# A change to a kernel

A Trainium2 kernel in Tile for eight cores. Each change is traced through the code before it is run; then its result is given, and at the end why.

## The inputs

From the reference program:

~~~python
kernel_name = 'mk_macaron_d1_jaxref_r8_d9d753'
~~~

The reference program's inputs, by name, type and shape, before any split over the cores:

~~~text
L0_attn_x: bfloat16 [32, 256, 128]
L0_attn_Wq: bfloat16 [128, 128]
L0_attn_Wk: bfloat16 [128, 128]
L0_attn_Wv: bfloat16 [128, 128]
L0_attn_Wo: bfloat16 [128, 128]
L0_attn_bo: bfloat16 [128]
L0_ffn_ln1_g: bfloat16 [128]
L0_ffn_ln1_b: bfloat16 [128]
L0_ffn_Wqkv: bfloat16 [128, 384]
L0_ffn_Wproj: bfloat16 [128, 128]
L0_ffn_ln2_g: bfloat16 [128]
L0_ffn_ln2_b: bfloat16 [128]
L0_ffn_Wgate: bfloat16 [128, 8]
L0_ffn_W1: bfloat16 [8, 128, 512]
L0_ffn_b1: bfloat16 [8, 512]
L0_ffn_W2: bfloat16 [8, 512, 128]
L0_ffn_b2: bfloat16 [8, 128]
~~~

## The kernel

This version passes the check below. Lines that stand in the diff are not repeated here, as marked.

~~~python
import math
import ml_dtypes
import numpy as np
import concourse.bass as bass
from concourse import mybir
from concourse.kernels.custom_comms.mesh import tile_mesh_allgather_device
dt = mybir.dt
AF = mybir.ActivationFunctionType
ALU = mybir.AluOpType
AX = mybir.AxisListType
F32, F16, BF16 = dt.float32, dt.float16, dt.bfloat16
GROUP = [list(range(8))]
EPS = 1e-5
CAPACITY = 2048.0
def input_shard_spec():
# ... lines 16 to 42 stand in the diff
    out = outs[0]
    PS = bass.MemoryType.PSUM
    cf_d = nc.inline_tensor(_f32_consts(), name="cf32")
    cb_d = nc.inline_tensor(_bf16_consts(), name="cbf16")
# ... lines 47 to 65 stand in the diff
            nc.sync.dma_start(out=xin[j][:], in_=xd[:, 4 * j : 4 * j + 4, :])
        rows = cp.tile([36, 128], BF16, name="rows")
        for i, k in enumerate(["L0_ffn_ln1_g", "L0_ffn_ln1_b", "L0_ffn_ln2_g", "L0_ffn_ln2_b"]):
            nc.sync.dma_start(out=rows[32 + i : 33 + i, :], in_=ins[k][:].rearrange("(o d) -> o d", o=1))
# ... lines 70 to 82 stand in the diff
        wg = cp.tile([128, 8], BF16, name="wg")
# ... lines 84 to 91 stand in the diff
        for i, k in enumerate(["L0_attn_Wq", "L0_attn_Wk", "L0_attn_Wv", "L0_attn_Wo"]):
            nc.sync.dma_start(out=wa[:, i, :], in_=ins[k][:, :])
        w1 = cp.tile([128, 8, 512], BF16, name="w1")
        w2 = cp.tile([128, 8, 4, 128], BF16, name="w2")
        def load_experts():
            for e in range(0, 8, 2):
                nc.sync.dma_start(
                    out=w1[:, e : e + 2, :], in_=ins["L0_ffn_W1"][e : e + 2, :, :].rearrange("e d f -> d e f")
                )
                nc.sync.dma_start(
                    out=w2[:, e : e + 2, :, :],
                    in_=ins["L0_ffn_W2"][e : e + 2, :, :].rearrange("e (c f) d -> f e c d", f=128),
# ... lines 104 to 138 stand in the diff
        V.tensor_copy(cols[:], prow[:])
# ... lines 140 to 153 stand in the diff
        order = mybir.DependencyInfo(mybir.DependencyClass.NoSync, mybir.DependencyReason.DATA)
        table = {"exp": None, "gelu": None}
        def act(kind, *args, **kw):
            ins_ = S.activation(*args, **kw)
            other = table["gelu" if kind == "exp" else "exp"]
            if other is not None:
                tc.add_manual_dep(ins_.ins, other.ins.name, order, reason="one activation table at a time")
            table[kind] = ins_
        def stats(src):
            st = mp.tile([128, 4, 6], F32, tag="bst", name="bst")
            mv = mp.tile([128, 4, 2], F32, tag="mv", name="mv")
            for t in range(4):
                V.bn_stats(st[:, t, :], src[:, t, :])
                V.bn_aggr(mv[:, t, :], st[:, t, :])
            ve = mp.tile([128, 4], F32, tag="ve", name="ve")
            V.tensor_scalar(out=ve[:], in0=mv[:, :, 1], scalar1=EPS, scalar2=None, op0=ALU.add)
            r = mp.tile([128, 4], F32, tag="r", name="r")
            G.tensor_tensor(out=r[:], in0=ve[:], in1=nhalf[:, 0:4], op=ALU.pow)
            return mv, r
        def normalize(dst, src, mv, r):
            for t in range(4):
                V.tensor_scalar(
                    out=dst[:, t, :], in0=src[:, t, :], scalar1=mv[:, t, 0:1], scalar2=r[:, t : t + 1],
                    op0=ALU.subtract, op1=ALU.mult,
                )
        def transposed(src, gcol, bcol, j):
            d16 = sp.tile([128, 512], F16, name=f"h16_{j}")
            dlo = sp.tile([128, 512], F16, name=f"hlo_{j}")
# ... lines 182 to 188 stand in the diff
                S.copy(d32[:], p[:])
            V.tensor_copy(d16[:], d32[:])
            G.tensor_tensor(out=dlo[:], in0=d32[:], in1=d16[:], op=ALU.subtract)
            return d16, dlo
# ... lines 193 to 362 stand in the diff
        bc = lambda a: a.rearrange("p (t o) -> p t o", o=1).to_broadcast([128, 4, 8])
        ew = expw.rearrange("p (o e) -> p o e", o=1).to_broadcast([128, 4, 8])
        def route(j, h16, hlo):
            pg = psm.tile([128, 4, 8], F32, tag="m", name="pg")
            for t in range(4):
                ts_ = slice(128 * t, 128 * t + 128)
                T.matmul(pg[:, t, :], h16[:, ts_], wg[:], start=True, stop=False)
                T.matmul(pg[:, t, :], hlo[:, ts_], wg[:], start=False, stop=True)
            lg = tl("lg")
            V.tensor_copy(lg[:], pg[:])
            mx1 = mp.tile([128, 4], F32, tag="mx1", name="mx1")
            V.tensor_reduce(out=mx1[:], in_=lg[:], axis=AX.X, op=ALU.max)
            ex = tl("ex")
            V.tensor_tensor(out=ex[:], in0=lg[:], in1=bc(mx1[:]), op=ALU.subtract)
            ee = tl("ee")
            act("exp", ee[:], ex[:], AF.Exp)
            sm = mp.tile([128, 4], F32, tag="sm", name="sm")
            V.tensor_reduce(out=sm[:], in_=ee[:], axis=AX.X, op=ALU.add)
            rs_ = mp.tile([128, 4], F32, tag="rs_", name="rs_")
            V.reciprocal(rs_[:], sm[:])
            def onehot(src, mxv, tag):
                w = tl(tag + "w")
                V.tensor_tensor(out=w[:], in0=src, in1=bc(mxv), op=ALU.is_equal)
                V.tensor_tensor(out=w[:], in0=w[:], in1=ew, op=ALU.mult)
                wm = mp.tile([128, 4], F32, tag=tag + "m", name=tag + "m")
                V.tensor_reduce(out=wm[:], in_=w[:], axis=AX.X, op=ALU.max)
                oh = tl(tag + "o")
                V.tensor_tensor(out=oh[:], in0=w[:], in1=bc(wm[:]), op=ALU.is_equal)
                return oh
            oh1 = onehot(lg[:], mx1[:], "o1")
            l2 = tl("l2")
            V.scalar_tensor_tensor(out=l2[:], in0=oh1[:], scalar=-3e38, in1=lg[:], op0=ALU.mult, op1=ALU.add)
            mx2 = mp.tile([128, 4], F32, tag="mx2", name="mx2")
            V.tensor_reduce(out=mx2[:], in_=l2[:], axis=AX.X, op=ALU.max)
            oh2 = onehot(l2[:], mx2[:], "o2")
            mkb = mp.tile([128, 4, 8], BF16, tag=f"mkb{j}", name="mkb")
            V.tensor_tensor(out=mkb[:], in0=oh1[:], in1=oh2[:], op=ALU.add)
            ge = mp.tile([128, 4, 8], F32, tag=f"ge{j}", name="ge")
            V.tensor_tensor(out=ge[:], in0=ee[:], in1=bc(rs_[:]), op=ALU.mult)
            V.tensor_tensor(out=ge[:], in0=ge[:], in1=mkb[:], op=ALU.mult)
            return ge, mkb
        def drop_over_capacity(ge, mkb):
            tot = psm.tile([128, 8], F32, tag="m", name="tot")
            for t in range(8):
                T.matmul(tot[:], oneb, mkb[t // 4][:, t % 4, :], start=t == 0, stop=t == 7)
            mine = mp.tile([128, 8], F32, tag="mine", name="mine")
            V.tensor_copy(mine[:], tot[:])
            every = mp.tile([128, 8, 8], F32, tag="every", name="every")
            tile_mesh_allgather_device(tc, every[:], mine[:], "R p f -> S p R f", replica_groups=GROUP)
            pcs = []
            for j in range(2):
                pc = psm.tile([128, 4, 8], F32, tag="m", name="pc")
                T.matmul(pc[:], trib, mkb[j][:], start=True, stop=False)
                for d in range(1, 4):
                    T.matmul(pc[:, d:4, :], oneb, mkb[j][:, 0 : 4 - d, :], start=False, stop=j == 0 and d == 3)
                if j:
                    for t in range(4):
                        T.matmul(
                            pc[:], oneb, mkb[0][:, t : t + 1, :].to_broadcast([128, 4, 8]), start=False, stop=t == 3
                        )
                cn = mp.tile([128, 4, 8], F32, tag=f"cn{j}", name="cn")
                V.tensor_copy(cn[:], pc[:])
                pcs.append(cn)
            wev = mp.tile([128, 8, 8], F32, tag="wev", name="wev")
            V.tensor_tensor(out=wev[:], in0=every[:], in1=rkm[:].rearrange("p (r e) -> p r e", r=8), op=ALU.mult)
            off = mp.tile([128, 8], F32, tag="off", name="off")
            V.tensor_reduce(out=off[:], in_=wev[:].rearrange("p r e -> p e r"), axis=AX.X, op=ALU.add)
            lim = mp.tile([128, 1, 8], F32, tag="lim", name="lim")
            V.tensor_scalar(out=lim[:, 0, :], in0=off[:], scalar1=-1.0, scalar2=CAPACITY, op0=ALU.mult, op1=ALU.add)
            for j in range(2):
                keep = tl("keep")
# ... lines 434 to 439 stand in the diff
                    ph = pst.tile([128, 512], F32, tag="st", name="ph")
                    T.matmul(ph[:], w1[:, e, 128 * c : 128 * c + 128], h16[:], start=True, stop=True)
# ... lines 442 to 450 stand in the diff
                        op0=ALU.mult, op1=ALU.add,
                    )
        def ffn(finish):
            xn = [sp.tile([128, 4, 128], F32, name=f"xn{j}") for j in range(2)]
            ge, mkb, h2 = {}, {}, {}
            def prep(j):
                mv, r1 = stats(x[j])
                r2 = mp.tile([128, 4], F32, tag="r2", name="r2")
                V.tensor_tensor(out=r2[:], in0=r1[:], in1=r1[:], op=ALU.mult)
                V.tensor_tensor(out=r2[:], in0=r2[:], in1=mv[:, :, 1], op=ALU.mult)
                V.tensor_scalar(out=r2[:], in0=r2[:], scalar1=EPS, scalar2=None, op0=ALU.add)
                r3 = mp.tile([128, 4], F32, tag="r3", name="r3")
                G.tensor_tensor(out=r3[:], in0=r2[:], in1=nhalf[:, 0:4], op=ALU.pow)
                r12 = mp.tile([128, 4], F32, tag="r12", name="r12")
                V.tensor_tensor(out=r12[:], in0=r1[:], in1=r3[:], op=ALU.mult)
                xh = wp.tile([128, 4, 128], F32, tag="xh", name="xh")
                normalize(xh, x[j], mv, r12)
                h = transposed(xh, g1c, be1c, j)
                normalize(xn[j], x[j], mv, r1)
                return h
            def emit(b, py):
                j, bb = divmod(b, 2)
                xs = xn[j][:, 2 * bb : 2 * bb + 2, :]
                V.tensor_tensor(out=xs, in0=xs, in1=py[:], op=ALU.add)
                if bb == 1:
                    mv2, rr = stats(xn[j])
                    xh = wp.tile([128, 4, 128], F32, tag="xh", name="xh")
                    normalize(xh, xn[j], mv2, rr)
                    h2[j] = transposed(xh, g2c, be2c, j)
                    ge[j], mkb[j] = route(j, *h2[j])
            attention(prep, True, wproj[:], None, emit)
            drop_over_capacity(ge, mkb)
            for j in range(2):
                experts(j, h2[j][0], xn[j], ge[j])
                finish(j, xn[j])
        def finish_first(j, xn):
            V.scalar_tensor_tensor(out=x[j][:], in0=xn[:], scalar=0.5, in1=x[j][:], op0=ALU.mult, op1=ALU.add)
        load_experts()
        ffn(finish_first)
        def prep_mid(j):
            mv, r1 = stats(x[j])
            xh = wp.tile([128, 4, 128], F32, tag="xh", name="xh")
            normalize(xh, x[j], mv, r1)
            return transposed(xh, None, None, j)
        def emit_mid(b, py):
            j, bb = divmod(b, 2)
            xs = x[j][:, 2 * bb : 2 * bb + 2, :]
            V.tensor_tensor(out=xs, in0=xs, in1=py[:], op=ALU.add)
        attention(prep_mid, False, wa[:, 3, :], bo[0:1, :], emit_mid)
        od = out[:, :, :].rearrange("(r b) (q p) d -> p r (b q) d", r=8, p=128)
        def finish_last(j, xn):
            xo = sp.tile([128, 512], BF16, name=f"xo{j}")
# ... lines 503 to 510 stand in the diff
                    out=od[:, r, 4 * j : 4 * j + 4, :], in_=gat[:, r, :].rearrange("p (t d) -> p t d", t=4)
                )
        ffn(finish_last)
~~~

## The check

Each version is built for the chip and then run in the instruction-level simulator with its race detector on. The run must end, and the outputs must be finite and agree with the reference within bounds. A version can fail by a data race, a semaphore race, a deadlock, NaN or inf, wrong values, a read of memory that it has not written, or a refusal by the build. The simulator fills memory that was never written with NaN and refuses most reads of bytes that still belong to an earlier tile. Tile gives a tile its slot at its first write; tiles of one tag take their slots in the order in which the code first writes them, while other ready work may be reordered; a deadlock over slots is found when the kernel is built. The race detector takes semaphore waits and drains, with what follows from them, as order. Queue order serves between TensorE's matmuls and transposes, except in the row-tile case below; on another engine it does not order a compute instruction's write after an earlier compute instruction's read, whatever the distance. It also counts as data races, when nothing orders them, two engines on one PSUM bank and 32-partition quadrant, reads included; two matmuls from different row tiles of one tiling mode into one bank and quadrant; and two Pool instructions in which different Q7 cores both read or both write the same 16 partitions, the cores being counted from each operand's start partition. A wait on an engine's compute instruction covers its earlier compute instructions. Most reads of SBUF or PSUM bytes last written under another tensor's name are refused, padding included.

## Change 1, to the kernel above

~~~diff
--- before.py
+++ after.py
@@ -16,27 +16,32 @@
     return {"L0_attn_x": (("core_a", "core_b", "hbm"), None, None)}
 def _f32_consts():
     p = np.arange(128)
-    i = p % 8
-    f = i % 4
+    f = (p % 64) // 8 % 4
     inv = (1.0 / 10000.0 ** (np.arange(0, 8, 2, dtype=np.float32) / np.float32(8.0))).astype(np.float32)
     ang = np.arange(256, dtype=np.float32)[None, :] * inv[f][:, None]
     cos, sin = np.cos(ang), np.sin(ang)
     sc = np.float32(1.0 / math.sqrt(8.0))
     ident = np.eye(128, dtype=np.float32)
-    rowmask = ((p[:, None] % 32) // 8 == np.arange(4)[None, :]).astype(np.float32)
     expw = np.tile(8.0 - np.arange(8, dtype=np.float32), (128, 1))
-    return np.concatenate([cos * sc, sin * sc, cos, sin, ident, rowmask, expw], axis=1).astype(np.float32)
+    return np.concatenate([cos * sc, sin * sc, cos, sin, ident, expw], axis=1).astype(np.float32)
 def _bf16_consts():
     p = np.arange(128)
     ident = np.eye(128)
-    diag = np.where(p[None, :] <= p[:, None], 0.0, -1e30)
     tri = (p[:, None] <= p[None, :]).astype(np.float64)
     ones = np.ones((128, 128))
-    return np.concatenate([ident, np.tile(diag, (1, 4)), tri, ones, np.tile(diag.T, (1, 4))], axis=1).astype(ml_dtypes.bfloat16)
-def _ksel():
-    return (
-        np.eye(32, 4, dtype=np.float16)[:, None, :, None] * np.ones((1, 1, 1, 512), dtype=np.float16)
-    )
+    return np.concatenate([ident, tri, ones], axis=1).astype(ml_dtypes.bfloat16)
+BIG = 60000.0
+def _f16_consts():
+    sel = np.zeros((128, 4, 2, 64))
+    for hp in range(2):
+        sel[48 + hp, :, hp, :] = 1.0
+    r = np.arange(64)
+    sel[64:, :, :] = BIG * np.eye(64)[:, None, None, :]
+    tq = np.zeros((128, 64))
+    tk = np.zeros((128, 64))
+    tq[64:] = -BIG * (r[None, :] < r[:, None])
+    tk[64:] = -BIG * (r[None, :] > r[:, None])
+    return np.concatenate([sel.reshape(128, 512), tq, tk], axis=1).astype(np.float16)
 def kernel(tc, ins, outs):
     nc = tc.nc
     V, S, G, T = nc.vector, nc.scalar, nc.gpsimd, nc.tensor
@@ -47,19 +52,22 @@
     rk_d = nc.inline_tensor(
         np.repeat((np.arange(8)[None, :] < np.arange(8)[:, None]).astype(np.float32), 8, axis=1), name="rkmask"
     )
-    ks_d = nc.inline_tensor(_ksel(), name="kselc")
+    ch_d = nc.inline_tensor(_f16_consts(), name="cf16")
     with (
         tc.tile_pool(name="const", bufs=1) as cp,
         tc.tile_pool(name="state", bufs=1) as sp,
         tc.tile_pool(name="work", bufs=2) as wp,
-        tc.tile_pool(name="small", bufs=3) as mp,
-        tc.tile_pool(name="pp", bufs=4) as pp,
+        tc.tile_pool(name="work1", bufs=1) as w1p,
+        tc.tile_pool(name="small", bufs=2) as mp,
         tc.tile_pool(name="psm", bufs=2, space=PS) as psm,
         tc.tile_pool(name="pst", bufs=3, space=PS) as pst,
-        tc.tile_pool(name="psx", bufs=3, space=PS) as psx,
+        tc.tile_pool(name="psx", bufs=2, space=PS) as psx,
+        tc.tile_pool(name="pso", bufs=1, space=PS) as pso,
     ):
-        cb = cp.tile([128, 128 * 11], BF16, name="cb")
+        cb = cp.tile([128, 128 * 3], BF16, name="cb")
         nc.scalar.dma_start(out=cb[:], in_=cb_d[:, :])
+        ch = cp.tile([128, 640], F16, name="ch")
+        nc.scalar.dma_start(out=ch[:], in_=ch_d[:, :])
         xin = [cp.tile([128, 4, 128], BF16, name=f"xin{j}") for j in range(2)]
         xd = ins["L0_attn_x"][:, :, :].rearrange("b (q p) d -> p (b q) d", p=128)
         for j in range(2):
@@ -70,13 +78,13 @@
         nc.sync.dma_start(out=rows[0:32, :], in_=ins["L0_ffn_b1"][:, :].rearrange("e (c f) -> (e c) f", f=128))
         wqkv = cp.tile([128, 384], BF16, name="wqkv")
         nc.scalar.dma_start(out=wqkv[:], in_=ins["L0_ffn_Wqkv"][:, :])
-        cf = cp.tile([128, 1024 + 128 + 4 + 8], F32, name="cf")
+        cf = cp.tile([128, 1024 + 128 + 8], F32, name="cf")
         nc.scalar.dma_start(out=cf[:, 1024:], in_=cf_d[:, 1024:])
         nc.scalar.dma_start(out=cf[:, 0:1024], in_=cf_d[:, 0:1024])
-        qst = [cp.tile([128, 4, 512], F16, name=f"qst{j}") for j in range(2)]
-        kst = [cp.tile([128, 4, 4, 512], F16, name=f"kst{j}") for j in range(2)]
-        for j in range(2):
-            nc.sync.dma_start(out=kst[j][96:128, :, :, :], in_=ks_d[:, :, :, :].to_broadcast([32, 4, 4, 512]))
+        qd = [cp.tile([128, 2, 8, 512], F16, name=f"qd{j}") for j in range(2)]
+        kz = [cp.tile([128, 8, 8, 2, 64], F16, name=f"kz{j}") for j in range(2)]
+        kd = [cp.tile([128, 2, 8, 512], F16, name="kd")] * 2
+        qz = [cp.tile([128, 8, 8, 2, 64], F16, name="qz")] * 2
         wa = cp.tile([128, 4, 128], BF16, name="wa")
         wproj = cp.tile([128, 128], BF16, name="wproj")
         nc.sync.dma_start(out=wproj[:], in_=ins["L0_ffn_Wproj"][:, :])
@@ -84,8 +92,10 @@
         nc.sync.dma_start(out=wg[:], in_=ins["L0_ffn_Wgate"][:, :])
         bo = cp.tile([1, 128], BF16, name="bo")
         nc.sync.dma_start(out=bo[:], in_=ins["L0_attn_bo"][:].rearrange("(o d) -> o d", o=1))
-        b2 = cp.tile([1, 8 * 128], BF16, name="b2")
-        nc.sync.dma_start(out=b2[:], in_=ins["L0_ffn_b2"][:, :].rearrange("e d -> (e d)").rearrange("(o d) -> o d", o=1))
+        b2 = cp.tile([32, 4, 128], BF16, name="b2")
+        G.memset(b2[:], 0.0)
+        for t in range(4):
+            nc.sync.dma_start(out=b2[8 * t : 8 * t + 8, t, :], in_=ins["L0_ffn_b2"][:, :])
         pid = nc.sync.partition_id()
         rkm = cp.tile([128, 64], F32, name="rkm")
         nc.sync.dma_start(out=rkm[:], in_=rk_d[bass.ds(pid, 1), :].to_broadcast([128, 64]))
@@ -104,35 +114,37 @@
                 )
         cosq, sinq, cosk, sink = (cf[:, 256 * i : 256 * (i + 1)] for i in range(4))
         id32 = cf[:, 1024:1152]
-        rowmask = cf[:, 1152:1156]
-        expw = cf[:, 1156:1164]
+        expw = cf[:, 1152:1160]
         idb = cb[:, 0:128]
-        mask4 = cb[:, 128:640]
-        trib = cb[:, 640:768]
-        oneb = cb[:, 768:896]
-        maskT4 = cb[:, 896:1408]
+        trib = cb[:, 128:256]
+        oneb = cb[:, 256:384]
         for i in range(24):
-            warm = psx.tile([128, 512], F32, tag="mx", name="warm")
-            T.matmul(warm[:], idb, mask4, start=True, stop=True)
+            warm = psx.tile([128, 384], F32, tag="mx", name="warm")
+            T.matmul(warm[:], idb, cb[:], start=True, stop=True)
+        zsel = ch[:, 0:512].rearrange("p (o c) -> p o c", o=1).to_broadcast([128, 16, 512])
         for j in range(2):
-            z = kst[j][0:96, :, :, :].rearrange("p a b t -> p (a b t)").bitcast(F32)
-            if j == 0:
-                V.memset(z[:, 0:2560], 0.0)
-                G.memset(z[:, 2560:4096], 0.0)
-            else:
-                G.memset(z, 0.0)
-            G.memset(qst[j][96:128, :, :].rearrange("p a t -> p (a t)").bitcast(F32), 0.0)
+            e_ = V if j == 0 else G
+            for d, c0 in ((kd[j], 576), (qd[j], 512))[j:]:
+                m = ch[:, c0 : c0 + 64].rearrange("p (o c) -> p o c", o=1).to_broadcast([128, 64, 64])
+                e_.tensor_copy(d[:, 0, :, :].rearrange("p a (b t) -> p (a b) t", t=64), m)
+                e_.memset(d[:, 1, :, :].rearrange("p a t -> p (a t)").bitcast(F32), 0.0)
+            for d in (qz[j], kz[j])[j:]:
+                dd = d[:].rearrange("p a b h t -> p (a b h t)").rearrange("p (u c) -> p u c", c=512)
+                (V.tensor_copy if j == 0 else S.copy)(dd, zsel)
         id16 = cp.tile([128, 128], F16, name="id16")
         V.tensor_copy(id16[:], idb)
         nhalf = cp.tile([128, 8], F32, name="nhalf")
         V.memset(nhalf[:], -0.5)
-        nm16 = [cp.tile([128, 2, 4, 32], F16, name=f"nm16_{i}") for i in range(2)]
-        for t_ in nm16:
-            V.memset(t_[:], 0.0)
-        scr = [nc.dram_tensor(f"scr{i}", [4, 128, 512], F16) for i in range(6)]
-        vaug = [cp.tile([128, 4, 16, 9], F16, name=f"vaug{j}") for j in range(2)]
+        scr = [nc.dram_tensor(f"scr{i}", [2, 2, 3, 8, 8, 512], F16) for i in range(6)]
+        mscr = [nc.dram_tensor(f"mscr{i}", [2, 8, 4, 64], F16) for i in range(12)]
+        vz = [cp.tile([128, 2, 4, 8, 18], F16, name=f"vz{j}") for j in range(2)]
         for j in range(2):
-            V.memset(vaug[j][:], 1.0)
+            G.memset(vz[j][:].rearrange("p a b c d -> p (a b c d)").bitcast(F32), 0.0)
+            for hp in range(2):
+                G.memset(vz[j][64 * hp : 64 * hp + 64, :, :, :, 9 * hp + 8 : 9 * hp + 9], 1.0)
+        prob = [cp.tile([128, 6 * 512], F16, name=f"prob{i}") for i in range(3)]
+        for t_ in prob:
+            G.memset(t_[:, 2048:3072].bitcast(F32), 0.0)
         prow = psm.tile([128, 36], BF16, tag="m", name="prow")
         T.transpose(prow[:], rows[:], idb[0:36, 0:36])
         cols = cp.tile([128, 36], F32, name="cols")
@@ -140,14 +152,25 @@
         b1c = cols[:, 0:32].rearrange("p (e c) -> p e c", e=8)
         g1c, be1c, g2c, be2c = (cols[:, 32 + i : 33 + i] for i in range(4))
         wv4 = wqkv[:].rearrange("p (h s i) -> p h s i", s=3, i=8)
+        perm = lambda a: a.rearrange("p (h i c) -> p h i c", h=2, i=8)
         wqr = cp.tile([128, 4, 128], BF16, name="wqr")
         wvf = cp.tile([128, 128], BF16, name="wvf")
+        wap = cp.tile([128, 2, 128], BF16, name="wap")
         V.tensor_copy(wvf[:].rearrange("p (h i) -> p h i", i=8), wv4[:, :, 2, :])
+        wv5 = wqkv[:].rearrange("p (c h s i) -> p s h i c", h=2, s=3, i=8)
         for j in range(2):
-            V.tensor_copy(wqr[:, 2 * j, :].rearrange("p (h i) -> p h i", i=8), wv4[:, :, j, :])
-            r = wqr[:, 2 * j + 1, :].rearrange("p (h i) -> p h i", i=8)
-            V.tensor_scalar(out=r[:, :, 0:4], in0=wv4[:, :, j, 4:8], scalar1=-1.0, scalar2=None, op0=ALU.mult)
-            V.tensor_copy(r[:, :, 4:8], wv4[:, :, j, 0:4])
+            r = perm(wqr[:, 2 * j + 1, :])
+            for hp in range(2):
+                V.tensor_copy(perm(wqr[:, 2 * j, :])[:, hp, :, :], wv5[:, j, hp, :, :])
+                V.tensor_scalar(
+                    out=r[:, hp, 0:4, :], in0=wv5[:, j, hp, 4:8, :], scalar1=-1.0, scalar2=None, op0=ALU.mult
+                )
+                V.tensor_copy(r[:, hp, 4:8, :], wv5[:, j, hp, 0:4, :])
+        for j in range(2):
+            for hp in range(2):
+                G.tensor_copy(
+                    perm(wap[:, j, :])[:, hp, :, :], wa[:, j, :].rearrange("p (c h i) -> p h i c", h=2, i=8)[:, hp, :, :]
+                )
         x = [sp.tile([128, 4, 128], F32, name=f"x{j}") for j in range(2)]
         for j in range(2):
             V.tensor_copy(x[j][:], xin[j][:])
@@ -182,7 +205,7 @@
             p = psm.tile([128, 512], F32, tag="m", name="ptr")
             for t in range(4):
                 T.transpose(p[:, 128 * t : 128 * t + 128], src[:, t, :], id32)
-            d32 = wp.tile([128, 512], F32, tag="d32", name="d32")
+            d32 = w1p.tile([128, 512], F32, tag="d32", name="d32")
             if gcol is not None:
                 S.activation(d32[:], p[:], AF.Identity, bias=bcol, scale=gcol)
             else:
@@ -193,170 +216,229 @@
         layer = [0]
         SC = 1.0 / math.sqrt(8.0)
         def project(j, h16, hlo, rope):
-            hl = wp.tile([128, 4, 512], F16, tag="hl", name="hl")
-            for w in range(2):
+            hl = wp.tile([128, 6, 512], F16, tag="hl", name="hl")
+            sd = scr[2 * layer[0] + j]
+            for w in (1, 0):
                 p = psm.tile([128, 512], F32, tag="m", name="pq")
-                wt = wqr[:, 2 * w, :] if rope else wa[:, w, :]
+                wt = wqr[:, 2 * w, :] if rope else wap[:, w, :]
                 T.matmul(p[:], wt, h16[:], start=True, stop=False)
                 T.matmul(p[:], wt, hlo[:], start=False, stop=True)
-                hi = hl[:, 2 * w, :]
+                hi = hl[:, 3 * w, :]
+                lo = hl[:, 4 if w else 2, :]
                 if rope:
                     cs = (cosq, cosk)[w].rearrange("p (o s) -> p o s", o=1).to_broadcast([128, 2, 256])
                     sn = (sinq, sink)[w].rearrange("p (o s) -> p o s", o=1).to_broadcast([128, 2, 256])
                     p2 = psm.tile([128, 512], F32, tag="m", name="pr")
                     T.matmul(p2[:], wqr[:, 2 * w + 1, :], h16[:], start=True, stop=False)
                     T.matmul(p2[:], wqr[:, 2 * w + 1, :], hlo[:], start=False, stop=True)
-                    t1 = wp.tile([128, 512], F32, tag="t1", name="t1")
-                    t2 = wp.tile([128, 512], F32, tag="t2", name="t2")
-                    t3 = wp.tile([128, 512], F32, tag="t3", name="t3")
+                    yield
+                    t1 = w1p.tile([128, 512], F32, tag="t1", name="t1")
+                    t2 = w1p.tile([128, 512], F32, tag="t2", name="t2")
+                    t3 = w1p.tile([128, 512], F32, tag="t3", name="t3")
                     r3 = lambda a: a.rearrange("p (b s) -> p b s", s=256)
                     V.tensor_tensor(out=r3(t1[:]), in0=r3(p[:]), in1=cs, op=ALU.mult)
                     V.tensor_tensor(out=r3(t2[:]), in0=r3(p2[:]), in1=sn, op=ALU.mult)
                     G.tensor_tensor(out=t3[:], in0=t1[:], in1=t2[:], op=ALU.add)
                     V.tensor_copy(hi, t3[:])
-                    G.tensor_tensor(out=hl[:, 2 * w + 1, :], in0=t3[:], in1=hi, op=ALU.subtract)
+                    G.tensor_tensor(out=lo, in0=t3[:], in1=hi, op=ALU.subtract)
                 else:
+                    yield
                     S.mul(hi, p[:], SC if w == 0 else 1.0)
                     V.scalar_tensor_tensor(
-                        out=hl[:, 2 * w + 1, :], in0=p[:], scalar=SC if w == 0 else 1.0, in1=hi,
-                        op0=ALU.mult, op1=ALU.subtract,
+                        out=lo, in0=p[:], scalar=SC if w == 0 else 1.0, in1=hi, op0=ALU.mult, op1=ALU.subtract,
                     )
-            sd = scr[2 * layer[0] + j]
-            nc.sync.dma_start(out=sd[:, :, :].rearrange("w p t -> p w t"), in_=hl[:])
-            for part, w in enumerate((0, 0, 1)):
+                V.tensor_copy(hl[:, 5 if w else 1, :], hi)
+                for hp in range(2):
+                    nc.sync.dma_start(
+                        out=sd[w, hp, :, :, :, :].rearrange("s i c t -> (i c) s t"),
+                        in_=hl[64 * hp : 64 * hp + 64, 3 * w : 3 * w + 3, :],
+                    )
+                zd, dd, n = (kz[j], kd[j], 24) if w else (qz[j], qd[j], 8)
+                srow = lambda hp, n: sd[w, hp, :, :, :, :].rearrange("s i c t -> (s i) c t")[0:n]
+                if w:
+                    for hp in range(2):
+                        nc.sync.dma_start(
+                            out=dd[8 * hp : 8 * hp + 8, :, :, :].rearrange("p c a t -> p c (a t)"),
+                            in_=srow(hp, 8).rearrange("p c t -> p (c t)").rearrange("p (o f) -> p o f", o=1).to_broadcast([8, 2, 4096]),
+                        )
+                else:
+                    for hp in range(2):
+                        nc.sync.dma_start(
+                            out=zd[8 * hp : 8 * hp + 8, :, :, hp, :],
+                            in_=srow(hp, 8).rearrange("p c (b t) -> p c b t", b=8),
+                        )
+                yield
+            nc.sync.dma_start(
+                out=qd[j][0:48, :, :, :].rearrange("p c a t -> p c (a t)"),
+                in_=sd[0, :, :, :, :, :].rearrange("h s i c t -> (h s i) (c t)").rearrange("p (o f) -> p o f", o=1).to_broadcast([48, 2, 4096]),
+            )
+            for hp in range(2):
                 nc.sync.dma_start(
-                    out=qst[j][32 * part : 32 * part + 32, :, :], in_=sd[w, :, :].rearrange("(g p) t -> p g t", g=4)
-                )
-            for v in range(4):
-                for part, w in enumerate((2, 3, 2)):
+                    out=kz[j][24 * hp : 24 * hp + 24, :, :, hp, :],
+                    in_=sd[1, hp, :, :, :, :].rearrange("s i c (b t) -> (s i) c b t", b=8),
+                )
+            hdup = w1p.tile([128, 8, 2, 64], F16, tag="hdup", name="hdup")
+            G.tensor_copy(hdup[:], h16[:].rearrange("p (b o k) -> p b o k", b=8, o=1).to_broadcast([128, 8, 2, 64]))
+            for bb in range(2):
+                pv = psm.tile([128, 4, 128], F32, tag="m", name="pv")
+                for kb in range(4):
+                    T.matmul(pv[:, kb, :], hdup[:, 4 * bb + kb, :, :].rearrange("p o k -> p (o k)"), wvf[:] if rope else wa[:, 2, :], start=kb == 0, stop=kb == 3)
+                for hp in range(2):
+                    ps = slice(64 * hp, 64 * hp + 64)
+                    S.copy(
+                        vz[j][ps, bb, :, :, 9 * hp : 9 * hp + 8],
+                        pv[ps, :, :].rearrange("p k (c h i) -> p k c h i", h=2, i=8)[:, :, :, hp, :],
+                    )
+                yield
+        clock, pending = [0], []
+        def later(n, fn):
+            pending.append((clock[0] + n, len(pending), fn))
+        def tick(all_=False):
+            while True:
+                clock[0] += 1
+                due = [e_ for e_ in pending if e_[0] <= clock[0]]
+                for e_ in due:
+                    pending.remove(e_)
+                for e_ in due:
+                    e_[2]()
+                if not (all_ and pending):
+                    break
+        raws = {}
+        def max_bank(b, n):
+            j, bb = divmod(b, 2)
+            gg, p = divmod(n, 5)
+            if n == 0:
+                raws[b] = mp.tile([128, 2, 5, 8], F32, tag="raw", name="raw")
+            raw = raws[b]
+            mx = psx.tile([128, 512], F32, tag="mx", name="mx")
+            jobs = [(p, 3, 0), (p, 2, 256), (p, 0, 448)] if p < 4 else [(c, 1, 128 * c) for c in range(4)]
+            for x_, (c, i, o) in enumerate(jobs):
+                c += 4 * gg
+                lw = qz[j][:, c, 4 * bb + i, :, :].rearrange("p h t -> p (h t)")
+                if i:
+                    T.matmul(
+                        mx[:, o : o + 64 * i], lw, kd[j][:, 1, c, 256 * bb : 256 * bb + 64 * i], start=x_ == 0, stop=False
+                    )
+                t0 = 256 * bb + 64 * i
+                T.matmul(
+                    mx[:, o + 64 * i : o + 64 * i + 64], lw, kd[j][:, 0, c, t0 : t0 + 64],
+                    start=False, stop=x_ == len(jobs) - 1,
+                )
+            V.tensor_reduce(
+                out=raw[:, gg, p, :], in_=mx[:].rearrange("p (s k) -> p s k", k=64), axis=AX.X, op=ALU.max, negate=True
+            )
+            if n == 9:
+                nm = mp.tile([128, 2, 4, 4], F16, tag="nm", name="nm")
+                G.tensor_copy(nm[:, :, :, 0], raw[:, :, 0:4, 7])
+                V.tensor_reduce(out=nm[:, :, :, 3], in_=raw[:, :, 0:4, 0:4], axis=AX.X, op=ALU.min)
+                V.tensor_reduce(out=nm[:, :, :, 2], in_=raw[:, :, 0:4, 4:7], axis=AX.X, op=ALU.min)
+                V.tensor_reduce(
+                    out=nm[:, :, :, 1], in_=raw[:, :, 4, :].rearrange("p g (c s) -> p g c s", s=2), axis=AX.X, op=ALU.min
+                )
+                ms = mscr[4 * layer[0] + b]
+                def turn():
+                    pn = psm.tile([32, 128], F16, tag="m", name="pn")
+                    T.transpose(pn[:], nm[:].rearrange("p g c i -> p (g c i)"), id16[:])
+                    nmT = mp.tile([32, 128], F16, tag="nmT", name="nmT")
+                    S.copy(nmT[:], pn[:])
                     nc.sync.dma_start(
-                        out=kst[j][32 * part + 8 * v : 32 * part + 8 * v + 8, :, v, :],
-                        in_=sd[w, :, :].rearrange("(g v i) t -> v i g t", g=4, v=4)[v, :, :, :],
+                        out=ms[:, :, :, :].rearrange("h c i q -> (c i) h q"), in_=nmT[:].rearrange("p (h q) -> p h q", h=2)
                     )
-            q16 = sp.tile([128, 512], F16, name=f"q16_{j}")
-            km16 = sp.tile([128, 4, 4, 128], F16, name=f"km16_{j}")
-            V.tensor_copy(q16[:], hl[:, 0, :])
-            for v in range(4):
-                V.tensor_scalar(
-                    out=km16[:, :, v, :], in0=hl[:, 2, :].rearrange("p (t k) -> p t k", k=128),
-                    scalar1=rowmask[:, v : v + 1], scalar2=None, op0=ALU.mult,
-                )
-            pv = psm.tile([128, 512], F32, tag="m", name="pv")
-            for t in range(4):
+                    for cpy in range(2):
+                        nc.sync.dma_start(
+                            out=qd[j][48:50, cpy, :, 256 * bb : 256 * bb + 256],
+                            in_=ms[:, :, :, :].rearrange("h c i q -> h c (i q)"),
+                        )
+                later(1, turn)
+        def score_bank(b, gg, p, pr):
+            j, bb = divmod(b, 2)
+            st = pst.tile([128, 512], F32, tag="st", name="st")
+            if p < 4:
+                jobs = [(p, 0, 0, 1, 0), (p, 0, 1, 3, 64), (p, 1, 2, 2, 256), (p, 2, 2, 1, 384), (p, 2, 3, 1, 448)]
+            else:
+                jobs = [(c, kb, kb, 1, 128 * c + 32 * (kb - 1)) for c in range(4) for kb in (1, 3)]
+            for x_, (c, kb, qb, n, o) in enumerate(jobs):
+                c += 4 * gg
+                t0 = 256 * bb + 64 * qb
                 T.matmul(
-                    pv[:, 128 * t : 128 * t + 128], h16[:, 128 * t : 128 * t + 128], wvf[:] if rope else wa[:, 2, :],
-                    start=True, stop=True,
-                )
-            S.copy(vaug[j][:, :, :, 0:8], pv[:].rearrange("p (t h i) -> p t h i", t=4, i=8))
-            return q16, km16
-        raws = {}
-        def max_unit(qk, b, i):
-            q16, km16 = qk[b // 2]
-            bb = b % 2
-            slot, g = divmod(i, 4)
-            qb, kb = ((0, 0), (1, 0), (1, 1))[slot]
-            if i == 0:
-                raws[b] = mp.tile([128, 3, 16], F32, tag="raw", name="raw")
-            raw = raws[b]
-            mx = psx.tile([128, 4, 128], F32, tag="mx", name="mx")
-            rs = slice(32 * g, 32 * g + 32)
-            T.matmul(
-                mx[:], q16[rs, 256 * bb + 128 * qb : 256 * bb + 128 * qb + 128],
-                km16[rs, 2 * bb + kb, :, :], start=True, stop=qb != kb, tile_position=(32 * g, 0),
-            )
-            if qb == kb:
-                m4 = mask4.rearrange("p (v k) -> p v k", v=4)
-                for c in range(4):
-                    ps = slice(32 * c, 32 * c + 32)
-                    T.matmul(
-                        mx[ps, :, 32 * c : 128], idb[ps, ps], m4[ps, :, 32 * c : 128],
-                        start=False, stop=True, tile_position=(32 * c, 32 * c),
-                    )
-            V.tensor_reduce(out=raw[:, slot, 4 * g : 4 * g + 4], in_=mx[:], axis=AX.X, op=ALU.max, negate=True)
-            if i == 11:
-                nm = nm16[b % 2]
-                r4 = lambda a: a.rearrange("p (g v) -> p g v", v=4)
-                V.tensor_copy(nm[:, 0, :, 0:4], r4(raw[:, 0, :]))
-                V.tensor_tensor(out=nm[:, 1, :, 0:4], in0=r4(raw[:, 1, :]), in1=r4(raw[:, 2, :]), op=ALU.min)
-                pn = psm.tile([128, 256], F16, tag="m", name="pn")
-                for q_ in range(2):
-                    T.transpose(pn[:, 128 * q_ : 128 * q_ + 128], nm[:, q_, :, :].rearrange("p g v -> p (g v)"), id16[:])
-                nmT = wp.tile([128, 256], F16, tag="nmT", name="nmT")
-                S.copy(nmT[:], pn[:])
-                for g_ in range(4):
-                    G.tensor_copy(
-                        qst[b // 2][96:128, g_, 256 * bb : 256 * bb + 256], nmT[32 * g_ : 32 * g_ + 32, :]
-                    )
-        def mask_T(dst, heads):
-            m4 = maskT4.rearrange("p (v q) -> p v q", v=4)
-            for c in range(4):
-                ps = slice(32 * c, 32 * c + 32)
+                    st[:, o : o + 64 * n], kz[j][:, c, 4 * bb + kb, :, :].rearrange("p h t -> p (h t)"),
+                    qd[j][:, 0 if kb == qb else 1, c, t0 : t0 + 64 * n], start=x_ == 0, stop=x_ == len(jobs) - 1,
+                )
+            if p < 4:
+                act("exp", pr[:, 512 * p : 512 * p + 512], st[:], AF.Exp)
+            else:
+                zp = pr[:, 2048:3072].rearrange("p (s z q) -> p s z q", z=2, q=64)
+                act("exp", zp[:, :, 1, :], st[:].rearrange("p (s q) -> p s q", q=64), AF.Exp)
+        def pv_pair(b, gg, p, pr, po):
+            j, bb = divmod(b, 2)
+            c = 4 * gg + p
+            o, z = 512 * p, 2048 + 256 * p
+            first = c == 0
+            for qt, kb, o_ in (
+                (0, 0, o), (0, 1, z), (1, 0, o + 128), (1, 1, o + 256), (1, 2, o + 384), (1, 3, z + 128),
+            ):
                 T.matmul(
-                    dst[ps, :, 0 : 32 * c + 32], idb[ps, ps], m4[ps, 0:heads, 0 : 32 * c + 32],
-                    start=False, stop=True, tile_position=(32 * c, 32 * c),
-                )
-        def score_units(b, wo, bias, emit):
-            j, bb = divmod(b, 2)
-            po = psm.tile([128, 2, 16, 9], F32, tag="m", name="po")
-            for g in range(4):
-                p0s = []
-                for vp in range(2):
-                    st0 = pst.tile([128, 2, 256], F32, tag="st", name="st0")
-                    for vi in range(2):
+                    po[:, qt, c, :], pr[:, o_ : o_ + 128], vz[j][:, bb, kb, c, :], start=first, stop=c == 7 and kb == 3,
+                )
+                first = False
+        def weigh(b, po, wo, bias, emit):
+            po4 = po[:].rearrange("p a c (h i) -> p a (c h) i", h=2)
+            rl = mp.tile([128, 2, 16, 1], F32, tag="rl", name="rl")
+            V.reciprocal(rl[:], po4[:, :, :, 8:9])
+            on = wp.tile([128, 2, 16, 8], F16, tag="on", name="on")
+            V.tensor_tensor(out=on[:], in0=po4[:, :, :, 0:8], in1=rl[:].to_broadcast([128, 2, 16, 8]), op=ALU.mult)
+            def turn():
+                pt = psm.tile([128, 256], F16, tag="m", name="pt")
+                for qb in range(2):
+                    T.transpose(pt[:, 128 * qb : 128 * qb + 128], on[:, qb, :, :].rearrange("p h i -> p (h i)"), id16[:])
+                oT = wp.tile([128, 256], F16, tag="oT", name="oT")
+                S.copy(oT[:], pt[:])
+                def out_():
+                    py = psm.tile([128, 2, 128], F32, tag="m", name="py")
+                    for qb in range(2):
+                        T.matmul(py[:, qb, :], oT[:, 128 * qb : 128 * qb + 128], wo, start=qb == 0, stop=qb == 1 and bias is None)
+                    if bias is not None:
                         T.matmul(
-                            st0[:, vi, :], kst[j][:, g, 2 * vp + vi, 256 * bb : 256 * bb + 128],
-                            qst[j][:, g, 256 * bb : 256 * bb + 256], start=vi == 0, stop=False,
+                            py[:], oneb[0:1, :], bias.rearrange("p (o d) -> p o d", o=1).to_broadcast([1, 2, 128]),
+                            start=False, stop=True,
                         )
-                    mask_T(st0, 2)
-                    p0 = pp.tile([128, 2, 256], F16, tag="p0", name="p0")
-                    act("exp", p0[:], st0[:], AF.Exp)
-                    p0s.append(p0)
-                    yield
-                st1 = pst.tile([128, 4, 128], F32, tag="st", name="st1")
-                for v in range(4):
-                    T.matmul(
-                        st1[:, v, :], kst[j][:, g, v, 256 * bb + 128 : 256 * bb + 256],
-                        qst[j][:, g, 256 * bb + 128 : 256 * bb + 256], start=v == 0, stop=False,
-                    )
-                mask_T(st1, 4)
-                p1 = pp.tile([128, 4, 128], F16, tag="p1", name="p1")
-                act("exp", p1[:], st1[:], AF.Exp)
-                yield
-                for v in range(4):
-                    h = 4 * g + v
-                    p0 = p0s[v // 2]
-                    T.matmul(po[:, 0, h, :], p0[:, v % 2, 0:128], vaug[j][:, 2 * bb, h, :], start=True, stop=True)
-                    T.matmul(po[:, 1, h, :], p0[:, v % 2, 128:256], vaug[j][:, 2 * bb, h, :], start=True, stop=False)
-                    T.matmul(po[:, 1, h, :], p1[:, v, :], vaug[j][:, 2 * bb + 1, h, :], start=False, stop=True)
-            rl = mp.tile([128, 2, 16, 1], F32, tag="rl", name="rl")
-            V.reciprocal(rl[:], po[:, :, :, 8:9])
-            on = wp.tile([128, 2, 16, 8], F16, tag="on", name="on")
-            V.tensor_tensor(out=on[:], in0=po[:, :, :, 0:8], in1=rl[:].to_broadcast([128, 2, 16, 8]), op=ALU.mult)
-            pt = psm.tile([128, 256], F16, tag="m", name="pt")
-            for qb in range(2):
-                T.transpose(pt[:, 128 * qb : 128 * qb + 128], on[:, qb, :, :].rearrange("p h i -> p (h i)"), id16[:])
-            oT = wp.tile([128, 256], F16, tag="oT", name="oT")
-            S.copy(oT[:], pt[:])
-            py = psm.tile([128, 2, 128], F32, tag="m", name="py")
-            for qb in range(2):
-                T.matmul(py[:, qb, :], oT[:, 128 * qb : 128 * qb + 128], wo, start=True, stop=bias is None)
-                if bias is not None:
-                    T.matmul(py[:, qb, :], oneb[0:1, :], bias, start=False, stop=True)
-            emit(b, py)
+                    emit(b, py)
+                later(2, out_)
+            later(2, turn)
+        def front(prep, j, rope):
+            h = prep(j)
+            yield
+            yield from project(j, *h, rope)
         def attention(prep, rope, wo, bias, emit):
-            qk = {}
-            h = prep(0)
-            qk[0] = project(0, *h, rope)
-            for i in range(12):
-                max_unit(qk, 0, i)
-            h = prep(1)
-            qk[1] = project(1, *h, rope)
-            for b in range(4):
-                i = 0
-                for _ in score_units(b, wo, bias, emit):
-                    if b < 3:
-                        max_unit(qk, b + 1, i)
-                        i += 1
+            for _ in front(prep, 0, rope):
+                pass
+            bg = front(prep, 1, rope)
+            for n in range(10):
+                max_bank(0, n)
+                tick()
+                next(bg, None)
+            prev = None
+            po = None
+            for u in range(9):
+                b, gg = divmod(u, 2)
+                if u < 8:
+                    pr = prob[u % 3]
+                for p in range(5):
+                    if u < 8:
+                        score_bank(b, gg, p, pr)
+                        if b < 3:
+                            max_bank(b + 1, 5 * gg + p)
+                    if prev is not None and p < 4:
+                        pb, pg, ppr = prev
+                        if pg == 0 and p == 0:
+                            po = pso.tile([128, 2, 8, 18], F32, tag="po", name="po")
+                        pv_pair(pb, pg, p, ppr, po)
+                        if pg == 1 and p == 3:
+                            weigh(pb, po, wo, bias, emit)
+                    tick()
+                    next(bg, None)
+                prev = (b, gg, pr)
+            tick(True)
             layer[0] += 1
         def tl(tag, dtype=F32):
             return mp.tile([128, 4, 8], dtype, tag=tag, name=tag)
@@ -434,6 +516,13 @@
                 V.tensor_tensor(out=keep[:], in0=pcs[j][:], in1=lim[:].to_broadcast([128, 4, 8]), op=ALU.is_le)
                 V.tensor_tensor(out=ge[j][:], in0=ge[j][:], in1=keep[:], op=ALU.mult)
         def experts(j, h16, xn, ge):
+            pgt = psm.tile([32, 128], F32, tag="m", name="pgt")
+            T.transpose(pgt[:], ge[:].rearrange("p t e -> p (t e)"), id32)
+            geT = mp.tile([32, 128], F16, tag="geT", name="geT")
+            V.tensor_copy(geT[:], pgt[:])
+            pb2 = psm.tile([128, 4, 128], F32, tag="m", name="pb2")
+            T.matmul(pb2[:], geT[:], b2[:], start=True, stop=True)
+            V.tensor_tensor(out=xn[:], in0=xn[:], in1=pb2[:], op=ALU.add)
             for e in range(8):
                 hm = wp.tile([128, 4, 512], F16, tag="hm", name="hm")
                 for c in range(4):
@@ -442,9 +531,11 @@
                     act("gelu", hm[:, c, :], ph[:], AF.Gelu, bias=b1c[:, e, c : c + 1])
                 pe = psx.tile([128, 4, 128], F32, tag="mx", name="pe")
                 for t in range(4):
-                    T.matmul(pe[:, t, :], oneb[0:1, :], b2[0:1, 128 * e : 128 * e + 128], start=True, stop=False)
                     for c in range(4):
-                        T.matmul(pe[:, t, :], hm[:, c, 128 * t : 128 * t + 128], w2[:, e, c, :], start=False, stop=c == 3)
+                        T.matmul(
+                            pe[:, t, :], hm[:, c, 128 * t : 128 * t + 128], w2[:, e, c, :],
+                            start=t == 0 and c == 0, stop=t == 3 and c == 3,
+                        )
                 for t in range(4):
                     V.scalar_tensor_tensor(
                         out=xn[:, t, :], in0=pe[:, t, :], scalar=ge[:, t, e : e + 1], in1=xn[:, t, :],
@@ -503,8 +594,8 @@
             V.scalar_tensor_tensor(
                 out=xo[:].rearrange("p (t d) -> p t d", t=4), in0=xn[:], scalar=0.5, in1=x[j][:], op0=ALU.mult, op1=ALU.add
             )
-            gat = sp.tile([128, 8, 512], BF16, name=f"gat{j}")
-            tile_mesh_allgather_device(tc, gat[:], xo[:], "R p f -> S p R f", replica_groups=GROUP)
+            gat = (kd[0][:, 1, :, :] if j else qz[0][:, 0:4, :, :, :].rearrange("p c b h t -> p (c b h t)").rearrange("p (r f) -> p r f", r=8)).bitcast(BF16)
+            tile_mesh_allgather_device(tc, gat, xo[:], "R p f -> S p R f", replica_groups=GROUP)
             for r in range(8):
                 eng = nc.sync if r % 2 == 0 else nc.scalar
                 eng.dma_start(
~~~

### Trace

1. Hunks in order.
   - Constants: `rowmask`, `diag`, `_ksel` go. `_f16_consts` is new (sel, tq, tk with BIG = 60000).
   - Pools: `small` 3 to 2, `pp` gone, `work1` and `pso` new, `psx` 3 to 2. `cb` and `cf` shrink.
   - Stacks: `qd`, `kz` are two tiles each. `kd`, `qz` are one tile repeated by `* 2`. `b2` becomes [32,4,128].
   - Set-up fills of these, plus `vz`, `prob`, `scr`, `mscr`; then `wqr` in permuted order and `wap`.
   - `d32` moves to `work1`. `project` becomes a generator. Max, score, PV and weigh are rewritten with delayed closures (`later`, `tick`). `attention` gets a background generator.
   - `experts`: the b2 term goes through a transpose of `ge`; one start per bank.
   - `gat` becomes a view of `qz[0]` or `kd[0]`.

2. Space in bytes per partition.
   - Const: cb 768, ch 1280, xin 2048, rows 256, wqkv 768, cf 4640, qd 32768, kz 32768, kd 16384, qz 16384, wa 1024, wproj 256, wg 32, bo 256, b2 1024, rkm 256, w1 8192, w2 8192, id16 256, nhalf 32, vz 4608, prob 18432, cols about 160, wqr 1024, wvf 256, wap 512, about 152576.
   - State: x 4096, h16/hlo 4096, xn 4096, xo 2048, giving 14336.
   - Work: 2 x (6144+2048+512+512+4096) = 26624. Work1: 4 x 2048 + 2048 = 10240.
   - Small: about 3904 x 2 = 7808.
   - Sum about 211600, against about 208 KiB. It fits by a narrow margin. PSUM is 2+3+2+1 = 8 banks.

3. Do the new matmuls contract correct rows? `kz` rows 24hp.. hold (khi, klo, khi) and `qd` rows hold (qhi, qhi, qlo), giving the three wanted products. Rows 48 and 49 pair `sel` = 1 with the negated max. Rows 64 to 127 pair BIG·eye with `tq`, which is -BIG where q < k. Copy 1 of `qd` has zeros there from `e_.memset(d[:, 1, ...])`. For maxima, `kd` rows 48 and 49 are zero because `tk` fills only `tk[64:]`. This closes.

4. Slots of a max bank: p = 0 gives i=3 at columns 0–255, i=2 at 256–447, i=0 at 448–511; these are reduced slots 0:4, 4:7 and 7, as `nm` reads them. Bank p=4 gives i=1 at 128c, two slots per c. Score bank p=4 writes slots 2c and 2c+1 of `zp` with z=1, and z=0 stays at the set-up zero. `pv_pair` reads 128 columns at 2048+256p and +128. Both agree.

5. Do the single starts hold? `po` has start only at c=0, first matmul. The Trainium skill states that `first_mm` clears the bits of the whole bank in the written quadrants, and a later matmul overwrites where the bit is clear. Each remaining column is first met with a clear bit. The same serves `mx`, `st`, `pe`, `py` and `pv`.

6. Legality. GpSimd operands `nm`, `raw`, `hdup`, `vz`, `prob` and `wap` are all SBUF, so its lack of a PSUM port is respected. `geT` F16 with `b2` BF16 are both 16-bit operands. `b2` is zeroed and then filled on its block diagonal, so the K=32 product is the sum over e of ge·b2.

7. The Pool memsets of `vz` start at 0 and then at 64, so cores 4–7 and then 0–3 write partitions 64–127. Can they meet? The bytes overlap in the same tile, so Tile records a write-after-write dependency. The printed lines show no unsynchronized write.

8. Can the psm tag (2 slots) deadlock? `pq` and `pr` are both held over a `yield`. With ten steps in `for n in range(10)`, the generator has 1 yield in `front`, 4 in the `w` loop when rope is set and when not, and 2 in the V loop, so it ends by n=7. `turn` of batch 0 is queued at n=9. No closure's tile falls between `pq` and its readers. Later tiles are each written and then read before the next pair is needed. Closed.

9. `gat` over `qz[0]` and `kd[0]`: both views are written only after the last attention's reads in program order, and the tile names are unchanged. The space inside `tile_mesh_allgather_device` is not printed.

10. Does one `kd` and one `qz` serve both j? The tiles are
`kd = [cp.tile([128, 2, 8, 512], F16, name="kd")] * 2`
and the same for `qz`. `attention` runs
`max_bank(0, n)`, `tick()`, `next(bg, None)`
with bg = `front(prep, 1, rope)`.
   - n=0: after max bank 0, `prep(1)`.
   - n=1: the w=1 matmuls, up to the first yield.
   - n=2: the rest of w=1, including `out=dd[8 * hp : 8 * hp + 8, ...]` with dd = `kd[1]`, the very tile `kd[0]`.
   - n=3: max bank 3 of batch 0 reads `kd[0]`, now holding the keys of j=1.
   - n=4: the rest of w=0 writes `zd` = `qz[1]`, also `qz[0]`.
   - n=5 to 9: both operands belong to j=1.
   In u=0 and 1, `max_bank(1, ...)` has j=0, bb=1 and reads the second sequence of j=1, that is batch 3. No later line rewrites j=0's rows.

11. Is this a race? Tile orders each DMA after the earlier matmul reads and before later ones by trace order, so it is not. The bytes are validly written, so no unwritten read is reported. The stored shift is simply another sequence's negated row maximum.

12. Does a wrong shift matter? The shift enters through `qd[j][48:50, ...]` and is common to all keys of a query row and head, so it cancels in `po4[..., 0:8] * rl`. It matters only through range: `act("exp", pr[...], st[:], AF.Exp)` writes fp16. A score more than about 11 above the stored maximum gives inf, and inf times the zeros of `vz` is NaN. A row about 17 below underflows to zero, and `V.reciprocal` of a zero sum gives inf and then 0·inf. A causal row near q=0 has only one or a few keys, so its true score and the foreign maximum differ by the order of the score spread.

13. How wide is that spread? The input draw is not printed. The kernel spends three-term fp16 products and a full max pass with a DRAM round trip on these scores, which fits scores too large for a bare fp16 exp. If the weights are small, the wrong shift is harmless.

14. Weighing: layout, banks, slots and space close. The certain fault of dataflow is step 10: in every attention, j=1 overwrites `kd` and `qz` before the maxima of batches 0 and 1 are finished. With wide scores its first symptom is overflow or a zero sum, hence NaN or inf; with narrow scores the softmax cancels it and the run passes. The forecast is a non-finite value, with a substantial chance of a pass.

Verdict before the run: it produces NaN or inf (chance of passing: 40 in 100).

### Result

The version produced NaN or inf.

~~~text
concourse.bass_interp.WorkerFailure: Worker process crashed during simulation: 1 (exit code 1), 2 (exit code 1), 3 (exit code 1), 4 (exit code 1), 5 (exit code 1), 6 (exit code 1), 7 (exit code 1), 8 (exit code 1)
Worker 1 raised bass_rust.NonfiniteError: the PE array's copy of I-663's weights has 3 nonfinite elements, 0.018310546875%
(The other workers' errors are in this exception's `raised`, and on stderr.)
~~~

## Trying a fix

Step 10 found this. The message's 3 nonfinite elements are 0.0183% of 16384, a 128 by 128 stationary operand; I-663 is likely a `pv_pair` matmul with `pr[:, o_ : o_ + 128]` as weights, where `Exp` past fp16's range left inf under the foreign row maxima.

~~~diff
--- before.py
+++ after.py
@@ -254,18 +254,4 @@
                         in_=hl[64 * hp : 64 * hp + 64, 3 * w : 3 * w + 3, :],
                     )
-                zd, dd, n = (kz[j], kd[j], 24) if w else (qz[j], qd[j], 8)
-                srow = lambda hp, n: sd[w, hp, :, :, :, :].rearrange("s i c t -> (s i) c t")[0:n]
-                if w:
-                    for hp in range(2):
-                        nc.sync.dma_start(
-                            out=dd[8 * hp : 8 * hp + 8, :, :, :].rearrange("p c a t -> p c (a t)"),
-                            in_=srow(hp, 8).rearrange("p c t -> p (c t)").rearrange("p (o f) -> p o f", o=1).to_broadcast([8, 2, 4096]),
-                        )
-                else:
-                    for hp in range(2):
-                        nc.sync.dma_start(
-                            out=zd[8 * hp : 8 * hp + 8, :, :, hp, :],
-                            in_=srow(hp, 8).rearrange("p c (b t) -> p c b t", b=8),
-                        )
                 yield
             nc.sync.dma_start(
@@ -291,4 +277,16 @@
                     )
                 yield
+        def fill_max(j):
+            sd = scr[2 * layer[0] + j]
+            srow = lambda w, hp: sd[w, hp, :, :, :, :].rearrange("s i c t -> (s i) c t")[0:8]
+            for hp in range(2):
+                nc.sync.dma_start(
+                    out=kd[j][8 * hp : 8 * hp + 8, :, :, :].rearrange("p c a t -> p c (a t)"),
+                    in_=srow(1, hp).rearrange("p c t -> p (c t)").rearrange("p (o f) -> p o f", o=1).to_broadcast([8, 2, 4096]),
+                )
+                nc.sync.dma_start(
+                    out=qz[j][8 * hp : 8 * hp + 8, :, :, hp, :],
+                    in_=srow(0, hp).rearrange("p c (b t) -> p c b t", b=8),
+                )
         clock, pending = [0], []
         def later(n, fn):
@@ -413,4 +411,5 @@
             for _ in front(prep, 0, rope):
                 pass
+            fill_max(0)
             bg = front(prep, 1, rope)
             for n in range(10):
@@ -422,4 +421,6 @@
             for u in range(9):
                 b, gg = divmod(u, 2)
+                if u == 2:
+                    fill_max(1)
                 if u < 8:
                     pr = prob[u % 3]
~~~

Batches 0 and 1 finish their maxima by the end of u=1; `fill_max(1)` then loads `kd` and `qz` before `max_bank(2, 0)` at u=2. The source is the DRAM scratch `scr`, so no tile is held longer and space stays near 211600 of about 212,800 bytes. The DMA count is unchanged. What remains is a fault the crash may have hidden, such as the Pool memsets of `vz` from partitions 0 and 64, or the reused memory of `gat`. Chance of passing: 77 in 100.

The patched version passed the check.

The pass confirms that keeping batches 0 and 1's maxima on j=0's rows removes the nonfinite values; the instruction behind I-663 stays an inference, and the patched version was not run on a chip. The patch cures the fault. It gives up loading j=1's `kd` and `qz` rows before batch 1's last max bank. By step 2's count, separate tiles would need 32768 more bytes and not fit.

## Why change 1 failed

The rule that decides the case comes from the code: a shift cancels in the softmax only while no exp overflows its fp16 output and the largest exps of each row do not underflow there. Tile keeps a shared tile's reads and writes in the order traced; it does not choose which half's data a read should see. Before the change each half had its own `q16_{j}` and `km16_{j}`, so that order could not matter.

A chip would be harmed: the same ordered stores give the same wrong maxima and out-of-range exponentials (not run).

The trace in hindsight. Step 10 decided it: `kd[1]` is `kd[0]`, rewritten at n=2, and `qz` at n=4. Its count holds against the generator's seven yields, and step 12's limits of about 11 and 17 also hold.

One sentence is too broad: step 11 calls the stored shift another sequence's negated row maximum. By step 10 itself, batch 0's banks 0 to 2 are right, banks 3 and 4 pair its own queries with batch 2's keys, and only banks 5 to 9 and all of batch 1's hold another sequence's maxima.

Step 13 was a guess about inputs that are not printed; the result settles that under the wrong shifts the scores are wide enough to leave fp16's range. Of step 12's two routes, overflow is the likely one: the message names weights of the PE array, as `pr` is in `pv_pair`, while a zero sum would first give inf in `rl`, which VectorE reads. Step 9 left the gather helper unseen, and step 7 asked about `vz`. The patched version keeps both and passed the check, so neither is the reported fault.

To carry over. When a change makes two list entries one tile and also runs the second half's producer as a generator between the first half's reads, step the generator by hand and check that the first half's last read is issued before the second half's load. Ordered accesses raise no race, only wrong data.
